# A change to a kernel

A Trainium2 kernel in Tile for eight cores. Each change is traced through the code before it is run; then its result is given, and at the end why.

## The inputs

From the reference program:

~~~python
kernel_name = 'mk_adj_preln_d2_adj_r2_ae166f'
~~~

The reference program's inputs, by name, type and shape, before any split over the cores:

~~~text
x: bfloat16 [1354, 512]
adj: bfloat16 [1354, 1354]
L0_gnn_W1: bfloat16 [512, 64]
L0_gnn_W2: bfloat16 [64, 64]
L0_gnn_W3: bfloat16 [512, 64]
L0_gnn_U1_0: bfloat16 [512, 512]
L0_gnn_U1_1: bfloat16 [512, 512]
L0_gnn_U2_0: bfloat16 [512, 512]
L0_gnn_U2_1: bfloat16 [512, 512]
L0_gnn_gamma: bfloat16 [512]
L0_gnn_beta: bfloat16 [512]
~~~

## The kernel

This version passes the check below.

~~~python
from contextlib import ExitStack
from collections import deque
from itertools import chain
import numpy as np
import concourse.bass as bass
import concourse.tile as tile
from concourse import mybir
from concourse.masks import make_identity
N = 1354
D = 512
DA = 64
C = 8
R = 170
S = 176
H = 88
H1 = R - H
NQ = C * S
KC = 11
L7 = N - 7 * R
NB = R - 128
BR = 3 * NB
BF = mybir.dt.bfloat16
F32 = mybir.dt.float32
I32 = mybir.dt.int32
ALU = mybir.AluOpType
ACT = mybir.ActivationFunctionType
AX = mybir.AxisListType
GROUPS = [list(range(8))]
P_TOP = 0.9
EPS = 1e-5
T_LO = 14490
NBIT = 11
HD = D // 2
PE_STEP = 1.35
ACT_STEP = 1.0
SIDE = 1.0 + 2.0**-10
UNIT = 1 << 16
def input_shard_spec():
    return {}
def kernel(tc, ins, outs):
    nc = tc.nc
    out = outs[0]
    x, adj = ins["x"], ins["adj"]
    W1, W2, W3 = ins["L0_gnn_W1"], ins["L0_gnn_W2"], ins["L0_gnn_W3"]
    U10, U11 = ins["L0_gnn_U1_0"], ins["L0_gnn_U1_1"]
    U20, U21 = ins["L0_gnn_U2_0"], ins["L0_gnn_U2_1"]
    gamma, beta = ins["L0_gnn_gamma"], ins["L0_gnn_beta"]
    pid = nc.sync.partition_id()
    why = "the index is below 8, so the rows stay inside the tensor"
    off = nc.s_assert_within(pid * R, min_val=0, max_val=7 * R, skip_runtime_bounds_check_because=why)
    off2 = nc.s_assert_within(
        pid * R + (L7 - ((pid + 1) // C) * (R - L7)), min_val=L7, max_val=N - (R - L7),
        skip_runtime_bounds_check_because=why,
    )
    row_ok = np.ones((C, 2, H), np.float32)
    row_ok[:, 1, H1:] = 0.0
    row_ok[7, 1, L7 - H :] = 0.0
    row_ok_t = nc.inline_tensor(row_ok.transpose(0, 2, 1).reshape(C * H, 2).copy(), name="row_ok")
    ET = mybir.EngineType
    with (
        tc.sbuf_pool(name="sb", bufs=1) as sb,
        tc.psum_pool(name="ps", bufs=1) as ps,
        tc.manual_schedule(engines={ET.PE, ET.Activation, ET.DVE, ET.Pool}),
    ):
        nc.scalar.preload_act_table_set("natural_log_exp_and_others")
        xm = sb.tile([H, 2, D], BF, name="xm")
        nc.gpsimd.memset(xm[64:H, 1, :], 0.0)
        def alloc_kt(nm):
            kt = sb.tile([DA + 1, NQ + 128], BF, name="kt" + nm)
            return kt, kt[0:DA, 0:NQ].rearrange("k (a r j) -> k a r j", a=2, r=C)
        def opened(*dst, sems=1):
            stack = ExitStack()
            cc = stack.enter_context(tc.collective(replica_groups=GROUPS, shared_outs=list(dst), sems=sems))
            return stack, cc
        kts = [alloc_kt("0"), alloc_kt("1")]
        kt_open = opened(kts[0][1])
        ident = sb.tile([128, 128], BF, name="ident")
        make_identity(nc, ident[:])
        identf = sb.tile([128, 128], F32, name="identf")
        make_identity(nc, identf[:])
        def own_rows(dst, src, width, eng):
            eng.dma_start(dst[:, 0, 0:width], src[bass.ds(off, H), :])
            eng.dma_start(dst[0 : L7 - H, 1, 0:width], src[bass.ds(off + H, L7 - H), :])
            eng.dma_start(dst[L7 - H : H1, 1, 0:width], src[bass.ds(off2, R - L7), :])
        own_rows(xm, x, D, nc.sync)
        w13 = sb.tile([128, 4, 128], BF, name="w13")
        nc.scalar.dma_start(w13[:, :, 0:DA], W3.rearrange("(c p) k -> p c k", p=128))
        nc.scalar.dma_start(w13[:, :, DA:128], W1.rearrange("(c p) k -> p c k", p=128))
        w2 = sb.tile([128, DA], BF, name="w2")
        nc.scalar.dma_start(w2[DA:128, :], W2[:, :])
        raw = sb.tile([H, 2, 8 * R], BF, name="raw")
        nc.gpsimd.memset(raw[:, :, N : 8 * R], 0.0)
        nc.gpsimd.memset(raw[64:H, 1, :], 0.0)
        own_rows(raw, adj, N, nc.sync)
        rok = sb.tile([H, 2], F32, name="rok")
        nc.sync.dma_start(rok[:], row_ok_t[bass.ds(pid * H, H), :])
        epst = sb.tile([128, 1], F32, name="epst")
        nc.vector.memset(epst[:], EPS)
        ones = sb.tile([128, 128], BF, name="ones")
        nc.vector.memset(ones[:], 1.0)
        onef = sb.tile([128, 1], F32, name="onef")
        nc.vector.memset(onef[:], 1.0)
        onesf = sb.tile([H, 128], F32, name="onesf")
        nc.gpsimd.memset(onesf[:], 1.0)
        def big(dt=F32):
            return ps.tile([128, 3, 512 if dt is F32 else 1024], dt, name="big", tag="big")
        def two():
            return ps.tile([128, 2, 512], F32, name="two", tag="two")
        def one(shape=(128, 512), dt=F32, tag="one", bufs=2):
            return ps.tile(list(shape), dt, name=tag, tag=tag, bufs=bufs)
        def tiny(shape):
            return one(shape, F32, "lb", 1)
        def rstd_of(rstd, mv):
            nc.scalar.activation(rstd, mv, ACT.Ln, bias=epst[0:H])
            nc.scalar.activation(rstd, rstd, ACT.Exp, scale=-0.5)
        def stats(mv, st, src):
            nc.vector.bn_stats(st, src)
            nc.vector.bn_aggr(mv, st)
        def aug(nm):
            kt = kts[int(nm)][0]
            nc.gpsimd.memset(kt[0:DA, NQ:], 0.0)
            nc.gpsimd.memset(kt[DA : DA + 1, 0:NQ], 0.0)
            v = kt[DA : DA + 1, 704:NQ].rearrange("p (r j) -> p r j", r=C)
            nc.gpsimd.memset(v[:, :, H1:H], -1e30)
            nc.gpsimd.memset(v[:, 7, L7 - H : H], -1e30)
            nc.gpsimd.memset(kt[DA : DA + 1, NQ:], -1e30)
            qt = sb.tile([DA + 1, S], BF, name="qt" + nm)
            nc.gpsimd.memset(qt[DA : DA + 1, :], 1.0)
            qb = sb.tile([DA + 1, 3, BR], BF, name="qb" + nm)
            nc.gpsimd.memset(qb[:], 0.0)
            for q in range(3):
                nc.gpsimd.memset(qb[DA : DA + 1, q, q * NB : (q + 1) * NB], 1.0)
            return kt, qt, qb
        att_in = [aug("0")]
        hg = sb.tile([H, 2, 640], BF, name="hg")
        hn = sb.tile([H, D], BF, name="hn")
        h = hg[:, :, 0:D]
        st0 = sb.tile([H, 2, 6], F32, name="st0")
        mv0 = sb.tile([H, 2, 2], F32, name="mv0")
        rstd0 = sb.tile([H, 2], F32, name="rstd0")
        nb0 = sb.tile([H, 1], F32, name="nb0")
        for a in range(2):
            stats(mv0[:, a, :], st0[:, a, :], xm[:, a, :])
        rstd_of(rstd0[:], mv0[:, :, 1])
        nc.vector.tensor_scalar(nb0[:], mv0[:, 1, 0:1], rstd0[:, 1:2], -1.0, op0=ALU.mult, op1=ALU.mult)
        nc.vector.tensor_scalar(
            hn[:], xm[:, 0, :], mv0[:, 0, 0:1], rstd0[:, 0:1], op0=ALU.subtract, op1=ALU.mult
        )
        nc.scalar.activation(hg[:, 1, 0:D], xm[:, 1, :], ACT.Relu, bias=nb0[:], scale=rstd0[:, 1:2])
        nc.vector.tensor_scalar_max(hg[:, 0, 0:D], hn[:], 0.0)
        def transpose_own(dst, src, engs):
            for c2 in range(2):
                pt = one((128, 2, 2, 128), BF)
                for a in range(2):
                    for cc in range(2):
                        c = c2 * 2 + cc
                        nc.tensor.transpose(
                            pt[:, cc, a, 0:H], src[:, a, c * 128 : (c + 1) * 128], ident[0:H, 0:H]
                        )
                engs[c2](
                    dst[:, c2 * 2 : c2 * 2 + 2, :].rearrange("p c (a i) -> p c a i", a=2),
                    pt[:, :, :, 0:H],
                )
        hT = sb.tile([128, 4, S], BF, name="hT")
        transpose_own(hT, hg, (nc.scalar.copy, nc.vector.tensor_copy))
        pq = one()
        for c in range(4):
            nc.tensor.matmul(pq[:, 0:S], w13[:, c, :], hT[:, c, :], start=c == 0, stop=c == 3)
        kq = sb.tile([128, S], BF, name="kq")
        nc.vector.tensor_copy(kq[0:DA, :], pq[0:DA, 0:S])
        def gather(dst, src, pat, **kw):
            with tc.collective(replica_groups=GROUPS, shared_outs=[dst], sems=1) as cc:
                (recv,) = cc.sems
                cc.remote_dma_broadcast_einops(dst, src, remote_sem=recv, **pat, **kw)
                cc.wait_inc(recv, 16, acquire=[dst])
        def gather_rows(dst, src):
            with tc.collective(replica_groups=GROUPS, shared_outs=[dst[:]], sems=2) as cc:
                for a in range(2):
                    da = dst[a * 64 : (a + 1) * 64]
                    cc.remote_dma_broadcast_einops(
                        da, src[:, a, :], remote_sem=cc.sems[a],
                        repeat="R (x c) f -> S (R x) c f", sizes={"c": KC},
                    )
                for a in range(2):
                    cc.wait_inc(cc.sems[a], 16, acquire=[dst[a * 64 : (a + 1) * 64]])
        def gather_kt(opened_, dst, src):
            stack, cc = opened_
            (recv,) = cc.sems
            cc.remote_dma_broadcast_einops(
                dst, src, remote_sem=recv, repeat="R k (a j) -> S k a R j", sizes={"a": 2}
            )
            cc.wait_inc(recv, 16, acquire=[dst])
            stack.close()
        gather_kt(kt_open, kts[0][1], kq[0:DA, :])
        nc.scalar.copy(kq[DA:128, :], pq[DA:128, 0:S])
        blk = sb.tile([128, 3, NB], F32, name="blk")
        for q in range(3):
            nc.vector.tensor_tensor(blk[:, q, :], identf[:, 0:NB], identf[:, NB : 2 * NB], ALU.add)
            nc.vector.tensor_tensor(blk[:, q, :], blk[:, q, :], identf[:, 2 * NB : BR], ALU.add)
        blk2 = blk[0:BR].rearrange("p a b -> p (a b)")
        def set_qb(qt, qb, eng):
            for q in range(3):
                eng(qb[0:DA, q, q * NB : (q + 1) * NB], qt[0:DA, 128:R])
        adjm = sb.tile([H, 2, NQ], BF, name="adjm")
        gap = adjm[:, :, 704:NQ].rearrange("p a (r j) -> p a r j", r=C)
        for a2 in range(2):
            nc.gpsimd.memset(gap[:, a2, :, H1:H], 0.0)
        for a2 in range(2):
            rv = raw[:, a2, :].rearrange("p (r i) -> p r i", r=C)
            for a, (j0, w) in enumerate(((0, H), (H, H1))):
                nc.vector.tensor_scalar(
                    adjm[:, a2, a * 704 : (a + 1) * 704].rearrange("p (r j) -> p r j", r=C)[:, :, 0:w],
                    rv[:, :, j0 : j0 + w], rok[:, a2 : a2 + 1], None, op0=ALU.mult,
                )
        rs = sb.tile([H, 2, 2], F32, name="rs")
        mT = sb.tile([128, KC, S], BF, name="mT")
        pq2 = one()
        nc.tensor.matmul(pq2[0:DA, 0:S], w2[DA:128, :], kq[DA:128, :], start=True, stop=True)
        nc.scalar.copy(att_in[0][1][0:DA, :], pq2[0:DA, 0:S])
        set_qb(att_in[0][1], att_in[0][2], nc.vector.tensor_copy)
        pn = one((128, 2, 128))
        for a in range(2):
            for c in range(4):
                nc.tensor.matmul(
                    pn[0:H, a, 0:DA], hT[:, c, a * H : (a + 1) * H], w13[:, c, 0:DA],
                    start=c == 0, stop=c == 3,
                )
            nc.tensor.matmul(
                pn[0:H, a, DA:128], kq[DA:128, a * H : (a + 1) * H], w2[DA:128, :],
                start=True, stop=True,
            )
        nc.scalar.copy(hg[:, :, D:640], pn[0:H, :, :])
        for a in range(2):
            nc.scalar.activation(
                mT[0:H].rearrange("p c i -> p (c i)")[:, 0:NQ], adjm[:, a, :], ACT.Copy,
                accum_out=rs[:, 0, a : a + 1],
            )
        adjc = sb.tile([128, KC, S], BF, name="adjc")
        with tc.collective(replica_groups=GROUPS, shared_outs=[adjc[:]], sems=4) as cc:
            for a2 in range(2):
                for a in range(2):
                    cc.remote_dma_broadcast_einops(
                        adjc[a2 * 64 : (a2 + 1) * 64, :, a * H : (a + 1) * H],
                        adjm[:, a2, a * 704 : (a + 1) * 704],
                        remote_sem=cc.sems[2 * a2 + a],
                        rearrange="R (x c) (S j) -> S (R x) c j", sizes={"c": KC},
                    )
            for a2 in range(2):
                for a in range(2):
                    cc.wait_inc(
                        cc.sems[2 * a2 + a], 16,
                        acquire=[adjc[a2 * 64 : (a2 + 1) * 64, :, a * H : (a + 1) * H]],
                    )
        HG = sb.tile([128, KC, 640], BF, name="HG", tag="HG")
        gather_rows(HG, hg)
        u10, u11, u20, u21 = [
            sb.tile([128, 4, D], BF, name=nm) for nm in ("u10", "u11", "u20", "u21")
        ]
        gam = sb.tile([H, D], BF, name="gam")
        bet = sb.tile([H, D], BF, name="bet")
        late_loads = {
            k: (t[:], u.rearrange("(c p) k -> p c k", p=128))
            for k, t, u in ((1, u10, U10), (2, u11, U11), (5, u21, U21), (6, u20, U20))
        }
        late_loads[7] = (gam[:], gamma[:].partition_broadcast(H))
        late_loads[8] = (bet[:], beta[:].partition_broadcast(H))
        adjT = sb.tile([128, KC, S], BF, name="adjT")
        s2 = sb.tile([128, KC, S], BF, name="s2")
        SF = sb.tile([128, KC, 2, C, H], BF, name="SF")
        SFv = SF[:].rearrange("p c a r (x b) -> p c (a r x) b", x=8)
        def adjacency(c4):
            n = min(4, KC - c4)
            pt = one((128, 4, 256), BF)
            for q in range(n):
                for a in range(2):
                    nc.tensor.transpose(
                        pt[:, q, a * H : (a + 1) * H], adjm[:, a, c4 + q : NQ : KC], ident[0:H, 0:H]
                    )
            nc.scalar.copy(adjT[:, c4 : c4 + n, :], pt[:, 0:n, 0:S])
        def gather_sf():
            with tc.collective(replica_groups=GROUPS, shared_outs=[SF[:]], sems=2) as cc:
                for a in range(2):
                    cc.remote_dma_broadcast_einops(
                        SF[:, :, a], s2[:, :, a * H : (a + 1) * H], remote_sem=cc.sems[a],
                        repeat="R p c i -> S p c R i",
                    )
                for a in range(2):
                    cc.wait_inc(cc.sems[a], 16, acquire=[SF[:, :, a]])
        att_in.append(aug("1"))
        dr = sb.tile([H, 2], F32, name="dr")
        rdr = sb.tile([128, S], F32, name="rdr")
        ddr = sb.tile([H, 2, H], F32, name="ddr")
        evq = deque()
        closing = []
        spare = [None]
        def warm(n):
            for _ in range(n):
                nc.tensor.matmul(spare[0][:, 0, :], ident[:], HG[:, 0, 0:512], start=True, stop=True)
        rings = {"one": (2, []), "two": (1, []), "spare": (1, [])}
        def hold(tag, alloc):
            n, ring = rings[tag]
            while (len(ring) >= n and not ring[-n][0]) or (closing and tag == "one"):
                yield None
            item = [False, 0.0, None]
            ring.append(item)
            return item, alloc()
        def later(item, cost, fn):
            item[1], item[2] = cost, fn
            evq.append(item)
        def until(item):
            while not item[0]:
                yield None
        def evacuate(budget):
            first = True
            while evq and (first or evq[0][1] <= budget):
                first = False
                item = evq.popleft()
                budget -= item[1]
                item[2]()
                item[0] = True
        step = [0]
        def from_step(k):
            while step[0] < k:
                yield None
        def settle():
            evacuate(1e9)
        ea = sb.tile([128, NQ], BF, name="ea")
        fa = sb.tile([128, NQ], BF, name="fa")
        eb = sb.tile([BR, 512], BF, name="eb")
        fb = sb.tile([BR, 512], BF, name="fb")
        eT = sb.tile([128, KC, S], BF, name="eT")
        nc.gpsimd.memset(eT[:, :, R:S], 1.0)
        tT = sb.tile([128, S], BF, name="tT")
        nc.gpsimd.memset(tT[:, R:S], 1.0)
        def keep_warm(rhs, n):
            if n <= 0:
                return
            pw = big()[:, 0, :]
            for _ in range(n):
                nc.tensor.matmul(pw, ident[0 : rhs.shape[0], :], rhs, start=True, stop=True)
        def e_transposed():
            for c0 in (0, 6):
                n = min(6, KC - c0)
                item, pt = yield from hold("one", lambda: one((128, 1024), BF))
                for c in range(c0, c0 + n):
                    nc.tensor.transpose(
                        pt[:, (c - c0) * 128 : (c - c0 + 1) * 128], ea[:, c:NQ:KC], ident[:]
                    )
                later(item, 0.7, lambda c0=c0, n=n, pt=pt: nc.scalar.copy(
                    eT[:, c0 : c0 + n, 0:128], pt[:, 0 : n * 128].rearrange("p (c f) -> p c f", c=n)
                ))
                yield 0.4
            item, pt = yield from hold("one", lambda: one((128, 4, 128), BF))
            for cl in range(4):
                nc.tensor.transpose(
                    pt[:, cl, 0:BR], eb[:, cl * 128 : (cl + 1) * 128], ident[0:BR, 0:BR]
                )
            def copies():
                nc.scalar.copy(
                    eT[:, 0:8, 128:R].rearrange("p (s c) r -> p c s r", s=2),
                    pt[:, :, 0 : 2 * NB].rearrange("p c (s r) -> p c s r", s=2),
                )
                nc.scalar.copy(eT[:, 8:11, 128:R], pt[:, 0:3, 2 * NB : BR])
            later(item, 0.7, copies)
            yield 0.25
        fs = sb.tile([128, NQ], BF, name="fs")
        def attention(idx, works, mid=None):
            kt, qt, qb = att_in[idx]
            nm = str(idx)
            cth = sb.tile([128, 2], F32, name="cth" + nm)
            nth = sb.tile([128, 1], F32, name="nth" + nm)
            w0 = sb.tile([128, 1], F32, name="w0" + nm)
            cnt = sb.tile([128, 1], F32, name="cnt" + nm)
            half = 1 << 7
            t2 = sb.tile([128, 3], I32, name="t2" + nm)
            tm = sb.tile([128, 3], I32, name="tm" + nm)
            t_first = T_LO + (1 << (NBIT - 1))
            nc.vector.memset(t2[:, 0:1], (t_first - half) * UNIT)
            nc.vector.memset(t2[:, 1:3], t_first * UNIT)
            thf, taf, tbf = [t2[:, i : i + 1].bitcast(F32) for i in range(3)]
            mass = sb.tile([128, 2], F32, name="mass" + nm)
            g2 = sb.tile([128, 3], F32, name="g2" + nm)
            nc.vector.memset(g2[:], 0.0)
            la = big()
            for g, (c0, w) in enumerate(((0, 512), (512, 512), (1024, 384))):
                nc.tensor.matmul(la[:, g, 0:w], qt[:, 0:128], kt[:, c0 : c0 + w], start=True, stop=True)
            lb = one((128, 512), F32, "lb", 1)
            for q in range(3):
                for cl in range(4):
                    c = 4 * q + cl
                    col = kt[:, c:NQ:KC] if c < KC else kt[:, NQ : NQ + 128]
                    nc.tensor.matmul(
                        lb[0:BR, cl * 128 : (cl + 1) * 128], qb[:, q, :], col,
                        start=q == 0 and cl == 0, stop=q == 2, skip_group_check=True,
                    )
            late = mid() if mid else None
            laf = la[:].rearrange("p g f -> p (g f)")[:, 0:NQ]
            m = sb.tile([128, 8], F32, name="m" + nm)
            for g, w in enumerate((512, 512, 384)):
                nc.vector.reduce_max(m[:, 4 + g : 5 + g], la[:, g, 0:w], axis=AX.X)
            nc.vector.reduce_max(m[:, 0:1], m[:, 4:7], axis=AX.X)
            nc.vector.tensor_scalar(m[:, 1:2], m[:, 0:1], -1.0, None, op0=ALU.mult)
            z = sb.tile([128, 2], F32, name="z" + nm)
            nc.scalar.activation(ea[:], laf, ACT.Exp, bias=m[:, 1:2], accum_out=z[:, 0:1])
            nc.vector.reduce_max(m[0:BR, 2:3], lb[0:BR, :], axis=AX.X)
            if late:
                late()
            pm = one()
            nc.tensor.transpose(pm[0:1, 0:BR], m[0:BR, 2:3], identf[0:BR, 0:BR])
            mrow = sb.tile([1, 3, NB], F32, name="mrow" + nm)
            nc.vector.reduce_max(
                mrow[:, 0, :], pm[0:1, 0:BR].rearrange("p (s r) -> p r s", s=3), axis=AX.X
            )
            if idx:
                for _ in range(3):
                    nc.tensor.matmul(pm[:, 128:512], ident[:], HG[:, 0, 0:384], start=True, stop=True)
            nc.vector.tensor_copy(mrow[:, 1:3, :], mrow[:, 0:1, :].broadcast_to([1, 2, NB]))
            pm2 = one()
            nc.tensor.matmul(
                pm2[0:BR, 0:1], mrow[:].rearrange("p a b -> p (a b)"), onef[0:1, :], start=True, stop=True
            )
            nc.scalar.mul(m[0:BR, 3:4], pm2[0:BR, 0:1], -1.0)
            if idx:
                for _ in range(4):
                    nc.tensor.matmul(pm2[:, 128:512], ident[:], HG[:, 0, 0:384], start=True, stop=True)
            nc.scalar.activation(
                eb[:], lb[0:BR, :], ACT.Exp, bias=m[0:BR, 3:4], accum_out=z[0:BR, 1:2]
            )
            def scan_a():
                nc.vector.scalar_tensor_tensor(
                    fa[:], ea[:], taf, ea[:], op0=ALU.is_ge, op1=ALU.mult, accum_out=mass[:, 0:1]
                )
            def scan_b():
                nc.vector.scalar_tensor_tensor(
                    fb[:], eb[:], tbf[0:BR], eb[:], op0=ALU.is_ge, op1=ALU.mult,
                    accum_out=mass[0:BR, 1:2],
                )
            def max_a():
                nc.vector.tensor_scalar(
                    fa[:], ea[:], taf, w0[:], op0=ALU.max, op1=ALU.add, accum_out=mass[:, 0:1]
                )
            def sign_a():
                nc.scalar.activation(fs[:], ea[:], ACT.Sign, bias=taf, scale=-SIDE, accum_out=cnt[:])
            main, fill = works
            et = e_transposed()
            spare[0] = big()
            closing.clear()
            for k in range(NBIT):
                s = 1 << (NBIT - 1 - k)
                step[0] = idx * NBIT + k
                if k == 0:
                    scan_a()
                    nc.vector.tensor_scalar(cth[:, 0:1], z[:, 0:1], P_TOP, None, op0=ALU.mult)
                    nc.vector.tensor_scalar(nth[:], z[:, 0:1], -P_TOP, None, op0=ALU.mult)
                    pz = tiny((128, 1))
                    nc.tensor.matmul(pz[0:BR], blk2, z[0:BR, 1:2], start=True, stop=True)
                    if idx == 0:
                        adjacency(0)
                        adjacency(4)
                        nc.vector.tensor_scalar(dr[:], rs[:, 0, :], 1.0, 1e-12, op0=ALU.add, op1=ALU.max)
                        nc.vector.reciprocal(dr[:], dr[:])
                        for a in range(2):
                            nc.vector.tensor_scalar(
                                ddr[:, a, :], identf[0:H, 0:H], dr[:, a : a + 1], None, op0=ALU.mult
                            )
                    scan_b()
                    nc.vector.tensor_scalar(cth[0:BR, 1:2], pz[0:BR], P_TOP, None, op0=ALU.mult)
                    if idx == 0:
                        adjacency(8)
                else:
                    sign_a()
                    nc.vector.scalar_tensor_tensor(
                        w0[:], taf, -NQ / 2.0, nth[:], op0=ALU.mult, op1=ALU.add
                    )
                    scan_b()
                    nc.vector.tensor_scalar(
                        tm[:], t2[:], float(((s >> 1) - s) * UNIT), None, op0=ALU.add
                    )
                    max_a()
                    evacuate(ACT_STEP)
                    if idx == 0 and k in late_loads:
                        nc.scalar.dma_start(*late_loads[k])
                pb = tiny((128, 1))
                nc.tensor.matmul(pb[0:BR], blk2, mass[0:BR, 1:2], start=True, stop=True)
                if k == 0:
                    nc.vector.tensor_scalar(
                        tm[:], t2[:], float(((s >> 1) - s) * UNIT), None, op0=ALU.add
                    )
                nc.vector.tensor_scalar(g2[0:BR, 2:3], pb[0:BR], cth[0:BR, 1:2], None, op0=ALU.is_ge)
                if k == 0:
                    nc.vector.tensor_scalar(
                        g2[:, 0:2], mass[:, 0:1].broadcast_to([128, 2]), cth[:, 0:1], None, op0=ALU.is_ge
                    )
                else:
                    nc.vector.scalar_tensor_tensor(
                        g2[:, 0:2], cnt[:].broadcast_to([128, 2]), thf,
                        mass[:, 0:1].broadcast_to([128, 2]), op0=ALU.mult, op1=ALU.is_le,
                    )
                nc.vector.scalar_tensor_tensor(
                    t2[:], g2[:], float(s * UNIT), tm[:], op0=ALU.mult, op1=ALU.add
                )
                if k == NBIT - 3 + idx:
                    closing.append(k)
                spent, cols = 0.0, 0
                if k > 0:
                    w = next(et, None) or 0.0
                    spent += w
                    cols += int(w / 0.43 * 1024)
                while k < NBIT - 1 and spent < PE_STEP:
                    w = next(main, None)
                    if w is None:
                        w = next(fill, None)
                    if w is None:
                        break
                    spent += w
                    cols += int(w / 0.43 * 1024)
                n_idle = max(0, -(-(2600 - cols) // 512))
                warm(min(n_idle, 2 if k == 0 else 9 if k < NBIT - 1 else 4))
            settle()
            closing.clear()
            for w in et:
                settle()
            for w in main:
                if w is None:
                    settle()
            settle()
            dga = sb.tile([128, 128], BF, name="dga" + nm)
            dgb = sb.tile([NB, NB], BF, name="dgb" + nm)
            nc.vector.tensor_scalar(dga[:], ident[:], taf, None, op0=ALU.mult)
            pT = one()
            nc.tensor.matmul(pT[:, 0:128], ones[:], dga[:], start=True, stop=True)
            nc.vector.tensor_scalar(dgb[:], ident[0:NB, 0:NB], tbf[0:NB], None, op0=ALU.mult)
            nc.tensor.matmul(pT[:, 128:R], ones[0:NB, :], dgb[:], start=True, stop=True)
            nc.vector.tensor_copy(tT[:, 0:R], pT[:, 0:R])
            keep_warm(HG[:, 0, 0:512], 5)
        def masked(each):
            def ge(c0, n):
                nc.vector.tensor_tensor(
                    mT[:, c0 : c0 + n, :], eT[:, c0 : c0 + n, :],
                    tT[:].unsqueeze(1).broadcast_to([128, n, S]), ALU.is_ge,
                )
            def mul(eng, c0, n):
                eng.tensor_tensor(
                    mT[:, c0 : c0 + n, :], mT[:, c0 : c0 + n, :], eT[:, c0 : c0 + n, :], ALU.mult
                )
            ge(0, 3)
            ge(8, 3)
            mul(nc.gpsimd, 8, 3)
            mul(nc.vector, 0, 3)
            each(0, 3)
            ge(3, 3)
            ge(6, 2)
            mul(nc.vector, 3, 3)
            each(3, 3)
            mul(nc.vector, 6, 2)
            each(8, 3)
            each(6, 2)
        def rowmm(dst, lt, rhs, extra):
            for c in range(KC):
                for a in range(2):
                    nc.tensor.matmul(
                        dst[0:H, a, :], lt[:, c, a * H : (a + 1) * H], rhs(c), start=c == 0, stop=False
                    )
                yield 0.43
            for a in range(2):
                nc.tensor.matmul(dst[0:H, a, :], ident[0:H, 0:H], extra[:, a, :], start=False, stop=True)
            yield 0.43
        def proj(dst, lts, start=True, stop=True):
            n = 4 * len(lts)
            i = 0
            for lt, u in lts:
                for c in range(4):
                    for a in range(2):
                        nc.tensor.matmul(
                            dst[0:H, a, :], lt[:, c, a * H : (a + 1) * H], u[:, c, :],
                            start=start and i == 0, stop=stop and i == n - 1,
                        )
                    i += 1
                    yield 0.43
        deg = sb.tile([H, 2], F32, name="deg")
        pos = sb.tile([H, 2], F32, name="pos")
        dinv = sb.tile([H, 2], F32, name="dinv")
        DI = sb.tile([128, KC, 1], F32, name="DI")
        xk = sb.tile([128, KC, S], BF, name="xk")
        ident2 = sb.tile([128, 128], BF, name="ident2")
        xf = sb.tile([H, 2, D], BF, name="xf")
        xfT = sb.tile([128, 4, S], BF, name="xfT")
        c1 = sb.tile([H, 2, D], BF, name="c1")
        C1 = sb.tile([128, KC, D], BF, name="C1", tag="C1")
        PT = sb.tile([128, KC, S], BF, name="PT")
        xb = sb.tile([H, 2, D], F32, name="xb")
        xaT = sb.tile([128, 4, S], BF, name="xaT")
        v1 = sb.tile([H, 2, D], BF, name="v1")
        V1 = sb.tile([128, KC, D], BF, name="V1")
        rb = sb.tile([H, 2, D], BF, name="rb")
        base = sb.tile([H, 2, D], BF, name="base")
        tail = []
        def pprime(cjs):
            for i0 in range(0, len(cjs), 2):
                js = cjs[i0 : i0 + 2]
                n = len(js)
                if tail:
                    if tail[0] % 3 == 1:
                        tail.append(big())
                    pp, item = tail[-1][:, (tail[0] - 1) % 3, :], [False, 0.0, None]
                    tail[0] += 1
                else:
                    item, pp = yield from hold("one", one)
                for q, cj in enumerate(js):
                    for ck in range(KC):
                        nc.tensor.matmul(
                            pp[:, q * S : (q + 1) * S], SFv[:, ck, :, cj], xk[:, ck, :],
                            start=ck == 0, stop=False,
                        )
                        if ck == 5:
                            yield 0.45
                    nc.tensor.matmul(
                        pp[:, q * S : (q + 1) * S], ident2[:], xk[:, cj, :], start=False, stop=True
                    )
                    if q == n - 1:
                        later(item, 0.45, lambda js=js, n=n, pp=pp: nc.scalar.activation(
                            PT[:, js[0] : js[0] + n, :],
                            pp[:, 0 : n * S].rearrange("p (c i) -> p c i", c=n), ACT.Copy, scale=0.5,
                        ))
                    yield 0.45
        def work0():
            yield from from_step(3)
            item, prs = yield from hold("one", one)
            for a in range(2):
                nc.tensor.matmul(
                    prs[:, S + a * H : S + (a + 1) * H], onesf[0:H, :], ddr[:, a, :], start=True, stop=True
                )
            for c in range(KC):
                nc.tensor.matmul(prs[:, 0:S], ones[:], adjc[:, c, :], start=c == 0, stop=c == KC - 1)
            junk = sb.tile([H, H], F32, name="junk")
            def degrees():
                nc.scalar.copy(rdr[:], prs[:, S : 2 * S])
                for a in range(2):
                    nc.vector.scalar_tensor_tensor(
                        junk[:], prs[0:H, a * H : (a + 1) * H], 1.0, ident[0:H, 0:H],
                        op0=ALU.mult, op1=ALU.mult, accum_out=rs[:, 1, a : a + 1],
                    )
                nc.gpsimd.tensor_tensor(deg[:], rs[:, 0, :], rs[:, 1, :], ALU.add)
                nc.gpsimd.tensor_scalar(deg[:], deg[:], 0.5, 1.0, op0=ALU.mult, op1=ALU.add)
                nc.gpsimd.tensor_scalar(pos[:], deg[:], 0.0, 1.0, op0=ALU.is_gt, op1=ALU.mult)
                nc.gpsimd.tensor_scalar(deg[:], deg[:], 1e-18, 1.0, op0=ALU.max, op1=ALU.mult)
                nc.gpsimd.tensor_scalar(ident2[:], ident[:], 2.0, 1.0, op0=ALU.mult, op1=ALU.mult)
                nc.gpsimd.tensor_tensor(s2[:], adjT[:], adjc[:], ALU.add)
            def inverse_root():
                nc.scalar.activation(dinv[:], deg[:], ACT.Ln)
                nc.scalar.activation(dinv[:], dinv[:], ACT.Exp, scale=-0.5)
                nc.gpsimd.tensor_tensor(dinv[:], dinv[:], pos[:], ALU.mult)
            later(item, 0.7, degrees)
            root = [False, 0.7, inverse_root]
            evq.append(root)
            yield 0.9
            it2, pr = yield from hold("two", two)
            for c in range(KC):
                for d in range(4):
                    nc.tensor.matmul(
                        pr[:, d // 2, (d % 2) * S : (d % 2 + 1) * S], HG[:, c, d * 128 : (d + 1) * 128],
                        adjT[:, c, :], start=c == 0 and d % 2 == 0, stop=False, skip_group_check=True,
                    )
                yield 0.3
            for d in range(4):
                for a in range(2):
                    o0 = (d % 2) * S + a * H
                    nc.tensor.matmul(
                        pr[:, d // 2, o0 : o0 + H], h[:, a, d * 128 : (d + 1) * 128], ident[0:H, 0:H],
                        start=False, stop=a == 1, skip_group_check=True,
                    )
            def xf_out(b):
                nc.vector.tensor_tensor(
                    xfT[:, 2 * b : 2 * b + 2, :], pr[:, b, 0 : 2 * S].rearrange("p (c i) -> p c i", c=2),
                    rdr[:].unsqueeze(1).broadcast_to([128, 2, S]), ALU.mult,
                )
            evq.append([False, 0.4, lambda: xf_out(0)])
            later(it2, 0.4, lambda: xf_out(1))
            yield 0.3
            yield from until(root)
            gather_rows(DI, dinv[:].unsqueeze(2))
            nc.gpsimd.tensor_tensor(xk[:], adjT[:], DI[:].broadcast_to([128, KC, S]), ALU.mult)
            it3, _ = yield from hold("spare", lambda: None)
            pc = spare[0][:, 1:3, :]
            pj = proj(pc, [(hT, u10), (xfT, u11)])
            for _ in range(4):
                yield next(pj)
            yield from until(it2)
            yield from pj
            evq.append([False, 0.5, lambda: nc.scalar.copy(c1[:, 0, :], pc[0:H, 0, :])])
            later(it3, 0.5, lambda: nc.scalar.copy(c1[:, 1, :], pc[0:H, 1, :]))
            yield from until(it3)
            gather_rows(C1, c1)
            for a in range(2):
                nc.gpsimd.tensor_tensor(xb[:, a, :], xm[:, a, :], bet[:], ALU.add)
        pgen = chain(from_step(NBIT + 4), pprime(list(range(KC))))
        rest = work0()
        attention(0, (rest, pgen))
        kt1_open = opened(kts[1][1])
        RB = sb.tile([128, S], F32, name="RB")
        pk = one()
        pr_ = one()
        def k1_part(c0, n):
            for c in range(c0, c0 + n):
                nc.tensor.matmul(pr_[:, 0:S], ones[:], mT[:, c, :], start=c == 0, stop=c == 7)
                nc.tensor.matmul(
                    pk[:, 0:S], HG[:, c, D:640], mT[:, c, :], start=c == 0, stop=c == 7
                )
        masked(k1_part)
        nc.scalar.activation(RB[:], pr_[:, 0:S], ACT.Ln)
        nc.scalar.activation(RB[:], RB[:], ACT.Exp, scale=-1.0)
        k1 = sb.tile([DA, S], BF, name="k1")
        nc.vector.tensor_tensor(k1[:], pk[0:DA, 0:S], RB[0:DA, :], ALU.mult)
        gather_kt(kt1_open, kts[1][1], k1[:])
        nc.vector.tensor_tensor(att_in[1][1][0:DA, :], pk[DA:128, 0:S], RB[DA:128, :], ALU.mult)
        set_qb(att_in[1][1], att_in[1][2], nc.vector.tensor_copy)
        def xa_part(d):
            px = one()
            for c in range(KC):
                nc.tensor.matmul(
                    px[:, 0:S], HG[:, c, d * 128 : (d + 1) * 128], mT[:, c, :],
                    start=c == 0, stop=c == KC - 1,
                )
            return lambda: nc.vector.tensor_tensor(xaT[:, d, :], px[:, 0:S], RB[:], ALU.mult)
        for d in range(3):
            xa_part(d)()
        def work1():
            gather_sf()
            item, pv = yield from hold("two", two)
            yield from proj(pv, [(xaT, u21)])
            evq.append([False, 0.5, lambda: nc.scalar.copy(v1[:, 0, :], pv[0:H, 0, :])])
            later(item, 0.5, lambda: nc.scalar.copy(v1[:, 1, :], pv[0:H, 1, :]))
            it2, _ = yield from hold("spare", lambda: None)
            pr2 = spare[0][:, 1:3, :]
            yield from rowmm(pr2, adjT, lambda c: C1[:, c, :], c1)
            evq.append([False, 0.5, lambda: nc.scalar.activation(
                rb[:, 0, :], pr2[0:H, 0, :], ACT.Copy, scale=dr[:, 0:1]
            )])
            later(it2, 0.5, lambda: nc.scalar.activation(
                rb[:, 1, :], pr2[0:H, 1, :], ACT.Copy, scale=dr[:, 1:2]
            ))
            yield from until(item)
            gather_rows(V1, v1)
            yield from until(it2)
            item, pz0 = yield from hold("two", two)
            for a in range(2):
                nc.tensor.matmul(pz0[0:H, a, :], ident[0:H, 0:H], h[:, a, :], start=True, stop=False)
            yield 0.45
            yield from proj(pz0, [(xaT, u20)], False, False)
            for a in range(2):
                nc.tensor.matmul(pz0[0:H, a, :], ident[0:H, 0:H], rb[:, a, :], start=False, stop=True)
            yield 0.45
            evq.append([False, 0.5, lambda: nc.scalar.copy(base[:, 0, :], pz0[0:H, 0, :])])
            later(item, 0.5, lambda: nc.scalar.copy(base[:, 1, :], pz0[0:H, 1, :]))
            yield from until(item)
        attention(1, (chain(rest, work1()), pgen), lambda: xa_part(3))
        G2 = sb.tile([128, KC, D], BF, name="G2", tag="C1")
        O = sb.tile([H, 2, 2, C, HD], BF, name="O", tag="HG")
        g_stack, g_cc = opened(G2[:], O[:], sems=7)
        pz_two = two()
        pz1 = [pz_two[:, 0, :], one()]
        prw = [pz_two[:, 1, :], tiny((128, 1))]
        def z_half(a, c):
            for hd in range(2):
                f = slice(hd * HD, (hd + 1) * HD)
                nc.tensor.matmul(
                    pz1[a][0:H, f], mT[:, c, a * H : (a + 1) * H], V1[:, c, f],
                    start=c == 0 and hd == 0, stop=False, skip_group_check=True,
                )
        Z_ORDER = (0, 1, 2, 3, 4, 5, 8, 9, 10, 6, 7)
        def row_sum(a, c):
            nc.tensor.matmul(
                prw[a][0:H, 0:1], mT[:, c, a * H : (a + 1) * H], ones[:, 0:1],
                start=c == 0, stop=c == 7,
            )
        def z_part(c0, n):
            for c in range(c0, c0 + n):
                row_sum(0, c)
                z_half(0, c)
        masked(z_part)
        dsum = sb.tile([H, 2, H], BF, name="dsum")
        rsum = sb.tile([H, 2, 2], F32, name="rsum")
        y0 = sb.tile([H, 2, D], F32, name="y0")
        x1 = sb.tile([H, 2, D], F32, name="x1")
        g2 = sb.tile([H, 2, D], BF, name="g2")
        st = sb.tile([H, 4, 6], F32, name="st")
        mv = sb.tile([H, 4, 2], F32, name="mv")
        rstd = sb.tile([H, 4], F32, name="rstd")
        sc = sb.tile([H, 2, 2], F32, name="sc")
        def norm_rows(a):
            nc.vector.tensor_scalar(
                dsum[:, a, :], ident[0:H, 0:H], prw[a][0:H, 0:1], None, op0=ALU.mult
            )
            nc.tensor.matmul(
                pz1[a][0:H, :], dsum[:, a, :], base[:, a, :], start=False, stop=True, skip_group_check=True
            )
        def ln_in(a):
            nc.vector.bn_stats(st[:, a, :], pz1[a][0:H, :])
            nc.vector.tensor_copy(rsum[:, a, 0:1], prw[a][0:H, 0:1])
            nc.vector.bn_aggr(mv[:, a, :], st[:, a, :])
            nc.vector.tensor_scalar(
                rsum[:, a, 1:2], rsum[:, a, 0:1], rsum[:, a, 0:1], EPS, op0=ALU.mult, op1=ALU.mult
            )
            nc.scalar.activation(rstd[:, a : a + 1], mv[:, a, 1:2], ACT.Ln, bias=rsum[:, a, 1:2])
            nc.scalar.activation(rstd[:, a : a + 1], rstd[:, a : a + 1], ACT.Exp, scale=-0.5)
            nc.vector.scalar_tensor_tensor(
                y0[:, a, :], pz1[a][0:H, :], mv[:, a, 0:1], gam[:], op0=ALU.subtract, op1=ALU.mult
            )
        def ln_out(a):
            nc.vector.scalar_tensor_tensor(
                x1[:, a, :], y0[:, a, :], rstd[:, a : a + 1], xb[:, a, :], op0=ALU.mult, op1=ALU.add
            )
            stats(mv[:, 2 + a, :], st[:, 2 + a, :], x1[:, a, :])
            rstd_of(rstd[:, 2 + a : 3 + a], mv[:, 2 + a, 1:2])
        def scales(a):
            nc.vector.tensor_tensor(sc[:, a, 0:1], rstd[:, 2 + a : 3 + a], dinv[:, a : a + 1], ALU.mult)
            nc.vector.tensor_scalar(
                sc[:, a, 1:2], mv[:, 2 + a, 0:1], sc[:, a, 0:1], -1.0, op0=ALU.mult, op1=ALU.mult
            )
        def send(i, a, f0, f1):
            g_cc.remote_dma_broadcast_einops(
                G2[a * 64 : (a + 1) * 64, :, f0:f1], g2[:, a, f0:f1], remote_sem=g_cc.sems[i],
                repeat="R (x c) f -> S (R x) c f", sizes={"c": KC},
            )
        norm_rows(0)
        ln_in(0)
        for c in Z_ORDER:
            row_sum(1, c)
            z_half(1, c)
        ln_out(0)
        norm_rows(1)
        tail.append(1)
        def p_pairs(n):
            got = len(evq) + n
            while len(evq) < got and next(pgen, False) is not False:
                pass
        ln_in(1)
        p_pairs(3)
        scales(0)
        nc.scalar.activation(g2[:, 0, :], x1[:, 0, :], ACT.Relu, bias=sc[:, 0, 1:2], scale=sc[:, 0, 0:1])
        ln_out(1)
        scales(1)
        nc.scalar.activation(
            g2[:, 1, 0:HD], x1[:, 1, 0:HD], ACT.Relu, bias=sc[:, 1, 1:2], scale=sc[:, 1, 0:1]
        )
        nc.vector.tensor_scalar(
            hn[:, HD:D], x1[:, 1, HD:D], sc[:, 1, 0:1], sc[:, 1, 1:2], op0=ALU.mult, op1=ALU.add
        )
        nc.vector.tensor_scalar_max(g2[:, 1, HD:D], hn[:, HD:D], 0.0)
        send(0, 0, 0, D)
        send(1, 1, 0, HD)
        send(2, 1, HD, D)
        g_cc.wait_inc(g_cc.sems[0], 16, acquire=[G2[0:64]])
        g_cc.wait_inc(g_cc.sems[1], 16, acquire=[G2[64:128, :, 0:HD]])
        settle()
        while next(pgen, False) is not False:
            settle()
        settle()
        keep_warm(V1[:, 0, :], 4)
        o = sb.tile([H, 2, 2, HD], BF, name="o")
        pieces = [(hd, a) for hd in range(2) for a in range(2)]
        def piece(i):
            hd, a = pieces[i]
            py = one()
            for c in range(KC):
                nc.tensor.matmul(
                    py[0:H, 0:HD], PT[:, c, a * H : (a + 1) * H], G2[:, c, hd * HD : (hd + 1) * HD],
                    start=c == 0, stop=c == KC - 1,
                )
            nc.vector.tensor_tensor(
                o[:, hd, a, :], py[0:H, 0:HD], x1[:, a, hd * HD : (hd + 1) * HD], ALU.add
            )
            g_cc.remote_dma_broadcast_einops(
                O[:, hd, a], o[:, hd, a, :], remote_sem=g_cc.sems[3 + i], repeat="R p f -> S p R f"
            )
        def landed(i):
            hd, a = pieces[i]
            g_cc.wait_inc(g_cc.sems[3 + i], 16, acquire=[O[:, hd, a]])
            w, w7 = ((H, H), (H1, L7 - H))[a]
            f = slice(hd * HD, (hd + 1) * HD)
            nc.sync.dma_start(
                out[0 : 7 * R, f].rearrange("(r i) d -> i r d", r=7)[a * H : a * H + w],
                O[0:w, hd, a, 0:7, :],
            )
            nc.scalar.dma_start(out[7 * R + a * H : 7 * R + a * H + w7, f], O[0:w7, hd, a, 7, :])
        piece(0)
        piece(1)
        g_cc.wait_inc(g_cc.sems[2], 16, acquire=[G2[64:128, :, HD:D]])
        landed(0)
        piece(2)
        landed(1)
        piece(3)
        landed(2)
        landed(3)
        g_stack.close()
~~~

## The check

Each version is built for the chip and then run in the instruction-level simulator with its race detector on. The run must end, and the outputs must be finite and agree with the reference within bounds. A version can fail by a data race, a semaphore race, a deadlock, NaN or inf, wrong values, a read of memory that it has not written, or a refusal by the build. The simulator fills memory that was never written with NaN and refuses most reads of bytes that still belong to an earlier tile. Tile gives a tile its slot at its first write; tiles of one tag take their slots in the order in which the code first writes them, while other ready work may be reordered; a deadlock over slots is found when the kernel is built.

## Change 1, to the kernel above

~~~diff
--- before.py
+++ after.py
@@ -5,6 +5,8 @@
 import concourse.bass as bass
 import concourse.tile as tile
 from concourse import mybir
+from concourse.kernels.custom_comms.operand import DstId, remote_transfer
+from concourse.libnrt import PhysicalAddress, get_dma_mask_from_physical, logical_to_physical_core_id
 from concourse.masks import make_identity
 N = 1354
 D = 512
@@ -870,12 +872,30 @@
             nc.vector.tensor_tensor(
                 o[:, hd, a, :], py[0:H, 0:HD], x1[:, a, hd * HD : (hd + 1) * HD], ALU.add
             )
-            g_cc.remote_dma_broadcast_einops(
-                O[:, hd, a], o[:, hd, a, :], remote_sem=g_cc.sems[3 + i], repeat="R p f -> S p R f"
-            )
+            to_first(i, hd, a)
+        def route(arm, rank):
+            first = logical_to_physical_core_id(arm.logical - arm.logical % C)
+            core = logical_to_physical_core_id(arm.logical - arm.logical % C + rank)
+            return PhysicalAddress.from_phys(first), get_dma_mask_from_physical(core, first)
+        def to_first(i, hd, a):
+            for arm in tc.SwitchCoreId([ET.Pool], n=128):
+                rank = arm.logical % C
+                pa, mask = route(arm, rank)
+                g_cc.remote_dma_fused([
+                    remote_transfer(
+                        dst_ids=[DstId(rid=pa.rid, pnc=pa.pnc)], dma_engine_mask=mask,
+                        remote_sem=g_cc.sems[3 + i].sem,
+                        src=o[:, hd, a, :], dst=O[:, hd, a, rank, :],
+                    )
+                ])
         def landed(i):
             hd, a = pieces[i]
-            g_cc.wait_inc(g_cc.sems[3 + i], 16, acquire=[O[:, hd, a]])
+            for arm in tc.SwitchCoreId([ET.Pool], n=128):
+                if arm.logical % C == 0:
+                    g_cc.wait_inc(
+                        g_cc.sems[3 + i], sum(route(arm, r)[1].bit_count() for r in range(C)),
+                        acquire=[O[:, hd, a]],
+                    )
             w, w7 = ((H, H), (H1, L7 - H))[a]
             f = slice(hd * HD, (hd + 1) * HD)
             nc.sync.dma_start(
~~~

### Trace

1. The hunks, in order.
 - Imports: `DstId`, `remote_transfer`, `PhysicalAddress`, `get_dma_mask_from_physical`, `logical_to_physical_core_id`. No buffer is touched.
 - `piece(i)`: the broadcast of `o[:, hd, a, :]` into `O[:, hd, a]` is replaced by `to_first(i, hd, a)`.
 - New `route(arm, rank)`: returns the address of the group's first core and an engine mask from core `rank` to it.
 - New `to_first`: in a per-core Pool switch, one transfer into `O[:, hd, a, rank, :]` with `g_cc.sems[3 + i]`.
 - `landed(i)`: the wait and its `acquire` of `O[:, hd, a]` stand only in arms with `arm.logical % C == 0`, and the target becomes a sum of mask bit counts.
 - Unchanged after that: the two output DMAs from `O`, on sync and scalar.

2. Names. `piece` calls `to_first` before its definition in the text, but `piece(0)` is called only after `route`, `to_first` and `landed` are all defined. `ET`, `C`, `O`, `o` and `g_cc` exist. This closes on the order of the calls.

3. Shapes of the transfer. `o[:, hd, a, :]` is [88, 256] bf16. `O` is [88, 2, 2, 8, 256], so `O[:, hd, a, rank, :]` is [88, 256] bf16. Rank 0 writes slot 0, rank 3 slot 3, rank 7 slot 7. The old pattern `"R p f -> S p R f"` put sender R in the same place. On the first core the destination indices therefore match.

4. Who receives? In `route`, `first` is computed from `arm.logical - arm.logical % C`. For logical 0 this is core 0; for logical 3, 3 − 3 = 0; for logical 7, 7 − 7 = 0. `dst_ids=[DstId(rid=pa.rid, pnc=pa.pnc)]` has one entry. So in each of the four pieces, eight senders write to core 0 only. The old broadcast had the sender dimension R on the source and the destination dimension S on the output, so each core received all eight slots.

5. Semaphore on the first core. Each sender passes `route(arm, rank)[1]` as its mask, and the first core waits for the sum of the same masks' bit counts for r = 0..7. The old target was 16 for all eight senders, consistent with two increments per sender; the new sum follows the masks. The Trainium skill's DMA page says that each participating engine's last descriptor posts a strongly ordered +1 that lands after that engine's data. Whether the fused call posts exactly one per mask bit is not printed. On what is printed, sender and waiter use the same function and arguments, so no disagreement is seen. The four pieces use `sems[3]` to `sems[6]` separately, and `sems=7` covers index 6.

6. Could another core hang? For logical 1..7 the `if arm.logical % C == 0` body is not emitted, so no wait on semaphores 3 to 6 is made there. Nothing increments these semaphores on those cores either. No hang follows from the printed lines. What `g_stack.close()` expects of them is not printed.

7. What do cores 1 to 7 then read? `landed(0)` continues outside the `if` and outside the switch:
 `nc.sync.dma_start(out[0 : 7 * R, f]...[a * H : a * H + w], O[0:w, hd, a, 0:7, :])` and `nc.scalar.dma_start(..., O[0:w7, hd, a, 7, :])`.
 These run on every core. Is there any other write to `O`? The search through the code gives `O = sb.tile(..., tag="HG")`, `opened(G2[:], O[:], sems=7)`, the transfer in `to_first`, and the acquire in `landed`. No memset, copy or local DMA writes `O`. Core 3's own result goes to core 0's `O`, not to its own. So on cores 1 to 7 the 88-row buffer receives no data at all.

8. What do these bytes hold? `O` shares tag "HG" in the pool with `bufs=1`, so it takes `HG`'s slot. `HG` is 11 × 640 × 2 = 14080 bytes a partition. `O` is 2 × 2 × 8 × 256 × 2 = 16384 bytes. Piece 0 (hd 0, a 0) occupies bytes 0 to 4095: gathered `HG` values written before the second phase. Piece 3 occupies 12288 to 16383, of which 14080 to 16383, 2304 bytes, lie past the end of `HG`. Slot 7 of piece 3 (bytes 15872 to 16383) was covered by neither tile on cores 1 to 7.

9. Could the acquire make the bytes valid on those cores? The only acquire of `O[:, hd, a]` is inside the first core's arm, which cores 1 to 7 do not take. Even if a static dependency is kept for the DMA behind the switch, it orders instructions and moves no data. The read in `landed(0)` is therefore of bytes that belonged to `HG`, and the last read reaches bytes that no instruction wrote.

10. Could the reads be harmless because only the first core's result counts? The output DMAs are not conditioned on the core, so they execute on all eight. A read of an earlier tile's bytes or of unwritten memory is refused when the DMA runs, before any comparison. If such a read were tolerated, cores 1 to 7 would still send old `HG` values and NaN fill into `out`. Only an evaluation that ignores both would let it through.

11. Remaining places. On core 0, `landed(i)` reads after the wait with its acquire, so each DMA follows the data as far as the printed lines show. `o[:, hd, a, :]` has a separate area per piece, so no send's source is overwritten. `HG` is last read by `keep_warm(HG[:, 0, 0:512], 5)` in `attention(1, ...)`, before `O` is opened; the remote writer's dependence on the peers' readiness lies in the `tc.collective` that `opened` enters, whose internals are not printed. Pool's switch reads no PSUM: `o` is in SBUF.

12. Weighing. The send to a single core joined to an unconditional read on all cores is certain on every schedule: `landed(0)` on cores 1 to 7 reads `O` with no write into it. It comes first, as a read of the `HG` tile's old bytes; NaN from piece 3 and wrong outputs would be its later effects. A builder objection to the fused call or the switch cannot be shown from the printed lines. The forecast is failure by a read of memory not written for this tile.

Verdict before the run: it reads memory that it has not written, or goes out of bounds (chance of passing: 14 in 100).

### Result

The version read memory that it had not written, or went out of bounds.

~~~text
concourse.bass_interp.WorkerFailure: Worker process crashed during simulation: 2 (exit code 1), 3 (exit code 1), 4 (exit code 1), 5 (exit code 1), 6 (exit code 1), 7 (exit code 1), 8 (exit code 1)
Worker 2 raised RuntimeError: Attempt to read data for sbuf tensor O_1121 (id: 102) accessed memory that's potentially conflicting with
- HG_244 (line 256, id: 34)
(The other workers' errors are in this exception's `raised`, and on stderr.)
~~~

## Trying a fix

Step 7, with steps 9 and 10, found it. Workers 2 to 8 match its cores 1 to 7; worker 2's message names O_1121 against HG_244, the old tile of tag "HG". Both output DMAs must stand in the first core's arm, on Pool, the only engine that the switch names.

~~~diff
--- before.py
+++ after.py
@@ -891,4 +891,6 @@
         def landed(i):
             hd, a = pieces[i]
+            w, w7 = ((H, H), (H1, L7 - H))[a]
+            f = slice(hd * HD, (hd + 1) * HD)
             for arm in tc.SwitchCoreId([ET.Pool], n=128):
                 if arm.logical % C == 0:
@@ -897,11 +899,11 @@
                         acquire=[O[:, hd, a]],
                     )
-            w, w7 = ((H, H), (H1, L7 - H))[a]
-            f = slice(hd * HD, (hd + 1) * HD)
-            nc.sync.dma_start(
-                out[0 : 7 * R, f].rearrange("(r i) d -> i r d", r=7)[a * H : a * H + w],
-                O[0:w, hd, a, 0:7, :],
-            )
-            nc.scalar.dma_start(out[7 * R + a * H : 7 * R + a * H + w7, f], O[0:w7, hd, a, 7, :])
+                    nc.gpsimd.dma_start(
+                        out[0 : 7 * R, f].rearrange("(r i) d -> i r d", r=7)[a * H : a * H + w],
+                        O[0:w, hd, a, 0:7, :],
+                    )
+                    nc.gpsimd.dma_start(
+                        out[7 * R + a * H : 7 * R + a * H + w7, f], O[0:w7, hd, a, 7, :]
+                    )
         piece(0)
         piece(1)
~~~

Cores 1 to 7 no longer read O, and the first core's DMAs wait for their arm's count. Pool now stops in landed(0) before piece(2) is sent, but every piece 0 leaves earlier, so no cycle forms. The risks are local DMAs inside a Pool arm, the mask counts, and out, which stays unwritten on cores 1 to 7 and fails if the check compares it there. A pass is slightly more likely than not. Chance of passing: 57 in 100.

The patched version passed the check.

The pass confirms that the first core's `O` fills and that its arm can hold both output DMAs; it was not run on a chip. The patch cures the read. It gives up the sync and scalar queues, and `landed(0)` on Pool now stands before the first core's `piece(2)` send. "Both output DMAs must stand in the first core's arm" is too strong: a local write of `O` on cores 1 to 7 would also make the read defined, though it would not make their `out` right.

## Why change 1 failed

Before the change the broadcast filled `O` on every core; after it only the first core's `O` is written. The arms announce different totals, so a dependent after the join waits for the largest count over the arms, and the join pads the other arms up to it; a met wait is no proof of data. A chip would not refuse the read: by the code those seven cores would store stale HG bytes, or bytes past them, to `out`.

The trace in hindsight. The forecast was right, by the real cause. Steps 7 and 8 decided it: no other write to `O`, and the HG slot beneath it. Step 10's "cores 1 to 7 would still send old `HG` values and NaN fill into `out`. Only an evaluation that ignores both would let it through" was not put to the test, since the read was refused. The patched version passes although by its code seven cores store nothing to `out`, which fits an evaluation that ignores those cores. Step 6 is right that nothing hangs, but not that semaphores 3 to 6 see neither wait nor increment on cores 1 to 7: in the failing version the output DMAs after the join wait there for the first core's total, and the join's padding supplies it. Steps 5 and 6 left open whether the fused call posts one increment per mask bit and what `g_stack.close()` expects; the patched version keeps both, so the simulator's pass shows that the first core's count is reached and that the close hangs nothing there. What is refused here is a read of an earlier tile's bytes, as in the message. Not run: the last piece's bytes 14080 to 16383 as NaN.

To carry over. When a broadcast becomes a send to one core, list every unconditional read of the destination and check, on each core that no longer receives, who writes those bytes under that tile's name, above all when the tile shares a tag with an earlier one.
